# A change to a kernel

A Trainium2 kernel in Tile for eight cores. Each change is traced through the code before it is run; then its result is given, and at the end why.

## The inputs

From the reference program:

~~~python
kernel_name = 'mk_conv_preact_d2_conv_nchw256_r4_3fde74'
~~~

The reference program's inputs, by name, type and shape, before any split over the cores:

~~~text
x: bfloat16 [32, 64, 56, 56]
L0_conv_w1: bfloat16 [32, 32, 3, 3]
L0_conv_w2: bfloat16 [32, 32, 3, 3]
L0_conv_g1: bfloat16 [32]
L0_conv_b1: bfloat16 [32]
L0_conv_g2: bfloat16 [64]
L0_conv_b2: bfloat16 [64]
L0_conv_g3: bfloat16 [32]
L0_conv_b3: bfloat16 [32]
L1_conv_dw_w: bfloat16 [64, 1, 3, 3]
L1_conv_dw_b: bfloat16 [64]
L1_conv_om_w: bfloat16 [216, 64]
L1_conv_om_b: bfloat16 [216]
L1_conv_vp_w: bfloat16 [64, 64]
L1_conv_vp_b: bfloat16 [64]
L1_conv_op_w: bfloat16 [64, 64]
~~~

## The kernel

This version passes the check below. Parts that the changes do not touch are left out, as marked.

~~~python
import numpy as np
import ml_dtypes
import concourse.bass as bass
import concourse.tile as tile
from concourse import mybir
from concourse.kernels.custom_comms.mesh import tile_mesh_allgather_device
from concourse.libnrt import PhysicalAddress
from concourse.replica_groups import get_dma_mask_from_physical, logical_to_physical_core_id
BF = mybir.dt.bfloat16
F32 = mybir.dt.float32
A = mybir.AluOpType
AF = mybir.ActivationFunctionType
ET = mybir.EngineType
GROUPS = [list(range(8))]
NPIX = 3136
EPS = 1e-5
CHUNKS = [[(0, 1), (1, 2), (3, 2), (5, 2)], [(0, 2), (2, 2), (4, 1), (5, 1), (6, 1)]]
SEM = (0, 0, 1, 1, 2, 3, 4, 5, 6)
PAIRS = {1: 0, 3: 2}
PAD = 58
PW = 56 + 2 * PAD
ROWS = (0, 9, 17, 25, 33, 41, 49, 56)
IDX = (0, 3, 4, 5, 8)
def input_shard_spec():
    return {"x": (("core_a", "core_b", "hbm"), None, None, None)}
def _consts():
    p = np.arange(128)
# ... lines 28 to 42 left out
    for qq in range(2):
        sel = n[:, None] == (2 * qq + mt)[None, :]
        mats.append(sel & (ca[:, None] == mc[None, :]))
        mats.append(sel & (cb[:, None] == mc[None, :]))
        mats.append(sel & (2 * ia[:, None] == mc[None, :]))
        mats.append(sel & (2 * ib[:, None] + 1 == mc[None, :]))
        mats.append(sel & (o4[:, None] == mc[None, :]))
    cb16 = np.concatenate([x.astype(np.float64) for x in mats], 1)
    o = np.arange(32)
# ... lines 52 to 60 left out
    cs = np.concatenate([x.astype(np.float64) for x in (ra, rb, r20, r21, sa, sb, s4)], 1)
    return cf, cb16.astype(ml_dtypes.bfloat16), cs.astype(ml_dtypes.bfloat16)
def kernel(tc, ins, outs):
    nc = tc.nc
    V, S, T, G = nc.vector, nc.scalar, nc.tensor, nc.gpsimd
# ... lines 66 to 72 left out
    lands = [[nc.dram_tensor(f"land{q}{k}", [8, 128, 8 * R * 56], BF) for k, (_, R) in enumerate(CHUNKS[q])] for q in range(2)]
    vds = [nc.dram_tensor(f"vpad{q}", [2, 60, 60 * 64], BF) for q in range(2)]
    def tt(o, a, b, op):
        V.tensor_tensor(out=o, in0=a, in1=b, op=op)
    def stt(o, a, s_, b, op0, op1):
        V.scalar_tensor_tensor(out=o, in0=a, scalar=s_, in1=b, op0=op0, op1=op1)
    with tc.tile_pool(name="const", bufs=1) as cp:
        CF = cp.tile([128, 256], F32, name="CF")
        CB = cp.tile([128, cb_np.shape[1]], BF, name="CB")
        CS = cp.tile([32, cs_np.shape[1]], BF, name="CS")
        PAIR, MSUM = CF[:, 0:128], CF[:, 128:256]
        ID = CB[:, 0:128]
        MASK = CB[:, 128:192]
        I2 = CB[:, 192:256]
        def PM(q, i):
            o = 256 + (q * 5 + i) * 128
            return CB[:, o : o + 128]
        DG = cp.tile([128, 9, 64], BF, name="DG")
        PAR = cp.tile([128, 8], F32, name="PAR")
        WOM = cp.tile([65, 3, 9, 8], BF, name="WOM")
        WV = cp.tile([128, 2, 8, 8], BF, name="WV")
        VB = cp.tile([1, 8, 8, 8], BF, name="VB")
        ONES = cp.tile([1, 128], BF, name="ONES")
        OPT = cp.tile([128, 2, 64], BF, name="OPT")
        DWB = cp.tile([128, 1], F32, name="DWB")
        HALF = cp.tile([128, 2, 2], F32, name="HALF")
        Xg = [cp.tile([128, 58, 60], BF, name=f"Xg{q}") for q in range(2)]
        Xn = [cp.tile([128, NPIX], BF, name=f"Xn{q}") for q in range(2)]
        Oq = [cp.tile([65, 49, 128], BF, name=f"O{q}") for q in range(2)]
        Vq = [cp.tile([128, 11, 704], BF, name="V0"), None]
        sSs = [cp.tile([128, 8, 64], BF, name=f"sS{i}") for i in range(2)]
        VBB = cp.tile([128, 64], F32, name="VBB")
        vss = {}
        FL = cp.tile([128, 9], F32, name="FL")
        FLS = cp.tile([128, 1], F32, name="FLS")
        FLA = cp.tile([128, 8], F32, name="FLA")
        ONEF = cp.tile([128, 1], F32, name="ONEF")
        FLJ = cp.tile([1, 8], F32, name="FLJ")
        FLI = cp.tile([1, 1], mybir.dt.int32, name="FLI")
        with tc.tile_pool(name="ph1", bufs=1) as pp, tc.tile_pool(name="tmp", bufs=2) as tp:
            W1a = pp.tile([128, 9, 64], BF, name="W1a")
            W1b = pp.tile([128, 9, 64], BF, name="W1b")
            W2a = pp.tile([128, 9, 64], BF, name="W2a")
            W2b = pp.tile([128, 9, 64], BF, name="W2b")
            Xa = pp.tile([128, NPIX], BF, name="Xa")
            Xb = pp.tile([128, NPIX], BF, name="Xb")
            w1s = pp.tile([32, 288], BF, name="w1s")
            w2s = pp.tile([32, 288], BF, name="w2s")
# ... lines 121 to 124 left out
            nc.gpsimd.dma_start(out=CB[:, 0:256], in_=cb_d[:, 0:256])
            for i, (Xt, base) in enumerate(((Xa, 0), (Xb, 16))):
                for c0, c1 in ((0, 1344), (1344, 3136)):
                    for d in range(2):
                        b0 = base + 8 * (d if i == 0 else 1 - d)
                        (nc.sync, nc.scalar)[d].dma_start(out=Xt[64 * d : 64 * d + 64, c0:c1], in_=xv[:, b0 : b0 + 8, c0:c1])
            ld = nc.sync.dma_start
            ld(out=w2s[:], in_=ins["L0_conv_w2"][:, :, :, :].rearrange("o i a b -> o (i a b)"))
            par = pp.tile([32, 8], BF, name="par")
# ... lines 134 to 137 left out
            omw = pp.tile([108, 2, 64], BF, name="omw")
            ld(out=omw[:], in_=ins["L1_conv_om_w"][:, :].rearrange("(s p) c -> p s c", s=2))
            omb = pp.tile([65, 216], BF, name="omb")
            ld(out=omb[64:65, :], in_=ins["L1_conv_om_b"][:].unsqueeze(0))
            vpw = pp.tile([64, 64], BF, name="vpw")
            ld(out=vpw[:], in_=ins["L1_conv_vp_w"][:, :])
            vpb = pp.tile([1, 64], BF, name="vpb")
            ld(out=vpb[:], in_=ins["L1_conv_vp_b"][:].unsqueeze(0))
            opw = pp.tile([64, 64], BF, name="opw")
            ld(out=opw[:], in_=ins["L1_conv_op_w"][:, :])
            dww = pp.tile([128, 9], BF, name="dww")
            dwb = pp.tile([128, 1], BF, name="dwb")
# ... lines 150 to 154 left out
            Sa = pp.tile([128, 58, 58], BF, name="Sa")
            Sb = pp.tile([128, 58, 58], BF, name="Sb")
# ... lines 157 to 162 left out
            def rpow(o, i, e):
                w = i.shape[1]
                V.tensor_scalar(out=o, in0=i, scalar1=EPS, scalar2=None, op0=A.add)
                G.tensor_tensor(out=o, in0=o, in1=HALF[:, 0 if e < 0 else 1, 0:w], op=A.pow)
            L1 = pp.tile([32, 9, 2, 4, 2, 8], BF, name="L1")
            L2 = pp.tile([32, 2, 9, 4, 2, 8], BF, name="L2")
# ... lines 169 to 173 left out
            def build(wps, dst, halves):
                p1 = wps.tile([128, 8, 64], F32, tag="wp1", bufs=2, name="wp1")
                p2 = wps.tile([128, 64], F32, tag="wp2", bufs=1, name="wp2")
                for t in range(9):
                    for d in range(2):
                        lt, r = halves(d, t)
                        o_ = p1[64 * d : 64 * d + 64, t, :] if t < 8 else p2[64 * d : 64 * d + 64, :]
                        T.matmul(o_, lhsT=lt, rhs=CS[:, r * 64 : r * 64 + 64], start=True, stop=True)
                V.tensor_tensor(out=dst[:, 0:8, :], in0=p1[:], in1=MASK.unsqueeze(1).to_broadcast([128, 8, 64]), op=A.mult)
                V.tensor_tensor(out=dst[:, 8, :], in0=p2[:], in1=MASK, op=A.mult)
            def l1(t, h):
                return L1[:, t, h].rearrange("o n q j -> o (n q j)")
            def l2(ab, t):
                return L2[:, ab, t].rearrange("o n q j -> o (n q j)")
            with tc.tile_pool(name="wps", bufs=1, space=bass.MemoryType.PSUM) as wps:
                build(wps, W1a, lambda d, t: (l1(t, d), 0))
                build(wps, W1b, lambda d, t: (l1(t, 1 - d), 1))
            NM = pp.tile([128, 2, 2], F32, name="NM")
            GS = pp.tile([128, 4], F32, name="GS")
            MG = pp.tile([128, 2], F32, name="MG")
            VG = pp.tile([128, 2], F32, name="VG")
            RG = pp.tile([128, 2], F32, name="RG")
            RI = pp.tile([128, 2], F32, name="RI")
            NEGM = pp.tile([128, 2], F32, name="NEGM")
            BS = pp.tile([128, 4], F32, name="BS")
            with tc.tile_pool(name="gps", bufs=1, space=bass.MemoryType.PSUM) as gps:
                jb = tp.tile([128, 1344], BF, tag="jb", bufs=1, name="jb")
                for i, Xt in enumerate((Xa, Xb)):
                    S.activation(out=jb[:], in_=Xt[:, 1792:3136], func=AF.Identity, scale=1.0 / NPIX, accum_out=BS[:, i : i + 1])
                    S.activation(out=jb[:], in_=Xt[:, 1792:3136], func=AF.Square, scale=1.0 / 56.0, accum_out=BS[:, 2 + i : 3 + i])
                for i, Xt in enumerate((Xa, Xb)):
                    nb = 4
                    bs = tp.tile([128, 7, 6], F32, tag="bs", name="bs")
# ... lines 207 to 213 left out
                gp = gps.tile([128, 4], F32, name="gp")
# ... lines 215 to 224 left out
            def sgn(St, k, src, bias, scale=1.0):
                S.activation(out=St[:, 1 + ROWS[k] : 1 + ROWS[k + 1], 1:57], in_=src.rearrange("p (y w) -> p y w", w=56), func=AF.Sign, bias=bias, scale=scale)
            RS = [slice(56 * ROWS[k], 56 * ROWS[k + 1]) for k in range(7)]
            for k in range(7):
                for i, (Xt, St) in enumerate(((Xa, Sa), (Xb, Sb))):
                    sgn(St, k, Xt[:, RS[k]], NEGM[:, i : i + 1])
            X1 = pp.tile([128, NPIX], F32, name="X1")
            X1b = pp.tile([128, NPIX], BF, name="X1b")
            AC = pp.tile([128, 3, 7], F32, name="AC")
            ST = pp.tile([128, 8], F32, name="ST")
            ALL = pp.tile([128, 8, 8], F32, name="ALL")
            tmp = pp.tile([128, 8], F32, name="tmp8")
            DM = pp.tile([128, 2], F32, name="DM")
            opp = pp.tile([64, 8, 8], BF, name="opp")
            dwf = pp.tile([128, 9], F32, name="dwf")
            Z = pp.tile([64, 960], BF, name="Z")
# ... lines 241 to 260 left out
            for q in range(2):
                for t in range(2):
                    for r0 in (0, 58):
                        ld(out=vds[q][t, r0 : r0 + 2, :].rearrange("r (a b) -> (r a) b", b=960), in_=Z[0:8, :])
                    flat = vds[q][t].rearrange("r c -> (r c)")
                    side = flat[1 * 3840 + 58 * 64 : 1 * 3840 + 58 * 64 + 57 * 3840].rearrange("(r c) -> r c", c=3840)[:, 0:256]
                    ld(out=side, in_=Z[0:57, 0:256])
            def prep_stats():
                tt(DM[:], NM[:, :, 0], MG[:], A.subtract)
                tt(ST[:, 2:3], DM[:, 0:1], RG[:, 0:1], A.mult)
                tt(ST[:, 1:2], DM[:, 1:2], RG[:, 1:2], A.mult)
                tt(tmp[:, 0:2], DM[:], DM[:], A.mult)
                tt(tmp[:, 0:2], tmp[:, 0:2], NM[:, :, 1], A.add)
                tt(tmp[:, 0:2], tmp[:, 0:2], RG[:], A.mult)
                tt(ST[:, 5:6], tmp[:, 0:1], RG[:, 0:1], A.mult)
                tt(ST[:, 4:5], tmp[:, 1:2], RG[:, 1:2], A.mult)
                tt(RM[:], RG[:], MG[:], A.mult)
            def prep_w2(wps):
                build(wps, W2a, lambda d, t: (l2(0, t), 2 + d))
                build(wps, W2b, lambda d, t: (l2(1, t), 2 + (1 - d)))
                pq = wps.tile([128, 8], F32, tag="wp2", bufs=1, name="pq")
                for lo, hi, sc in ((0, 1, 256), (1, 2, 384), (2, 4, 256), (4, 5, 384), (6, 8, 512)):
                    T.matmul(pq[:, lo:hi], lhsT=CS[:, sc : sc + 128], rhs=par[:, lo:hi], start=True, stop=True)
                V.tensor_copy(out=PAR[:, 0:5], in_=pq[:, 0:5])
                V.tensor_copy(out=PAR[:, 6:8], in_=pq[:, 6:8])
            def prep_om(wps):
                po = wps.tile([64, 2, 108], BF, tag="wm", bufs=1, name="po")
                for s in range(2):
                    T.transpose(po[:, s, :], omw[:, s, :], ID[0:108, 0:108])
                for src, p0, p1_ in ((po[:].rearrange("p s c -> p (s c)"), 0, 64), (omb[64:65, :], 64, 65)):
                    sv = src.rearrange("p (g j) -> p j g", j=27)
                    V.tensor_copy(out=WOM[p0:p1_, 0], in_=sv[:, 0:18:2, :])
                    V.tensor_copy(out=WOM[p0:p1_, 1], in_=sv[:, 1:18:2, :])
                    V.tensor_copy(out=WOM[p0:p1_, 2], in_=sv[:, 18:27, :])
                for t in range(9):
                    V.tensor_scalar(out=DG[:, t, :], in0=I2, scalar1=dwf[:, t : t + 1], scalar2=None, op0=A.mult)
            def prep_proj(wps):
                pv = wps.tile([64, 64], BF, tag="wm", bufs=1, name="pv")
# ... lines 299 to 302 left out
                pb = wps.tile([128, 64], F32, tag="wm", bufs=1, name="pb")
                T.matmul(pb[:], lhsT=ONES[:], rhs=vbv, start=True, stop=True)
                V.tensor_copy(out=VBB[:], in_=pb[:])
                pop = wps.tile([64, 64], BF, tag="wm", bufs=1, name="pop")
# ... lines 307 to 309 left out
            RM = pp.tile([128, 2], F32, name="RM")
            with tc.tile_pool(name="cps", bufs=4, space=bass.MemoryType.PSUM) as cps, tc.tile_pool(name="wps1", bufs=1, space=bass.MemoryType.PSUM) as wps:
# ... lines 312 to 315 left out
                def square1(s):
                    sq = tp.tile([128, 448], F32, tag="sq", name="sq")
                    S.activation(out=sq[:], in_=X1[:, 448 * s : 448 * s + 448], func=AF.Square, accum_out=AC[:, 1, s : s + 1])
                for s in range(7):
                    ps = cps.tile([128, 448], F32, tag="cv", name="ps")
# ... lines 321 to 325 left out
                    lk = tp.tile([128, 448], F32, tag="lk", name="lk")
                    S.mul(out=lk[:], in_=ps[:], mul=0.01)
                    V.scalar_tensor_tensor(out=X1[:, sl], in0=ps[:], scalar=1.0, in1=lk[:], op0=A.mult, op1=A.max, accum_out=AC[:, 0, s : s + 1])
                    jk = tp.tile([128, 448], F32, tag="jk", name="jk")
# ... lines 330 to 339 left out
            with tc.tile_pool(name="eps", bufs=1, space=bass.MemoryType.PSUM) as eps:
# ... lines 341 to 345 left out
                TT = pp.tile([128, 8], F32, name="TT")
                SA = pp.tile([128, 8], F32, name="SA")
                V.tensor_reduce(out=SA[:], in_=ALL[:].rearrange("p r f -> p f r"), op=A.add, axis=mybir.AxisListType.X)
                ep = eps.tile([128, 8], F32, name="ep")
                T.matmul(ep[:], lhsT=MSUM, rhs=SA[:], start=True, stop=True)
                V.tensor_copy(out=TT[:], in_=ep[:])
            c = lambda t_, i: t_[:, i : i + 1]
            D = pp.tile([128, 20], F32, name="D")
            KA, KX, GA, KB, GB, RAT, a1, s2b, cov, s2a, u0, u1, v1 = (c(D, i) for i in range(13))
            VE, SQ = D[:, 13:16], D[:, 16:19]
            g1, g2b, g2a, b2a, b2b, _, g3, b3 = (c(PAR, i) for i in range(8))
            def gpow(o, i):
                G.tensor_tensor(out=o, in0=i, in1=HALF[:, 0, 0 : i.shape[1]], op=A.pow)
# ... lines 359 to 374 left out
            U0 = tp.tile([128, 504], F32, tag="U", bufs=4, name="U")
# ... lines 376 to 384 left out
            def u3(k):
                if k > 0:
                    n = 56 * (ROWS[k + 1] - ROWS[k])
                    Us[k] = tp.tile([128, 504], F32, tag="U", bufs=4, name="U")
                    stt(Us[k][:, 0:n], X1[:, RS[k]], RAT, Xa[:, RS[k]], A.mult, A.add)
            def bin3(k):
                n = 56 * (ROWS[k + 1] - ROWS[k])
                sgn(Sb, k, Xb[:, RS[k]], GB, KB)
                sgn(Sa, k, Us[k][:, 0:n], GA, KX)
# ... lines 394 to 397 left out
            X4 = pp.tile([128, NPIX], BF, name="X4")
            AC4 = pp.tile([128, 2, 7], F32, name="AC4")
            ST4 = pp.tile([128, 2], F32, name="ST4")
            ALL4 = pp.tile([128, 8, 2], F32, name="ALL4")
            WR = [[pp.tile([128, 128], BF, name=f"WR{q}{i}") for i in range(4)] for q in range(2)]
            BH = pp.tile([128, 3, 2], BF, name="BH")
            def hilo(i, src):
                V.tensor_copy(out=BH[:, i, 0:1], in_=src)
                tt(BH[:, i, 1:2], src, BH[:, i, 0:1], A.subtract)
            def square4(s):
                sl = slice(448 * s, 448 * s + 448)
                sq = tp.tile([128, 448], F32, tag="sq", name="sq")
                if s % 2 == 0:
                    S.activation(out=sq[:], in_=X4[:, sl], func=AF.Square, accum_out=AC4[:, 1, s : s + 1])
                else:
                    V.scalar_tensor_tensor(out=sq[:], in0=X4[:, sl], scalar=1.0, in1=X4[:, sl], op0=A.mult, op1=A.mult, accum_out=AC4[:, 1, s : s + 1])
            def evac4(s, pss):
                sl = slice(448 * s, 448 * s + 448)
                lk = tp.tile([128, 448], F32, tag="lk", name="lk")
                S.copy(out=lk[:], in_=pss[1][:])
                tt(lk[:], pss[0][:], lk[:], A.add)
                V.scalar_tensor_tensor(out=X4[:, sl], in0=lk[:], scalar=0.01, in1=lk[:], op0=A.mult, op1=A.max, accum_out=AC4[:, 0, s : s + 1])
# ... lines 420 to 424 left out
            with tc.tile_pool(name="cps2", bufs=3, space=bass.MemoryType.PSUM) as cps:
                pss_s = []
                for s in range(7):
                    pss = [cps.tile([128, 448], F32, tag=f"cv{ab}", name=f"ps2{ab}") for ab in range(2)]
                    pss_s.append(pss)
                    for t in range(9):
                        dy, dx = t // 3, t % 3
                        for ab, (Wt, St) in enumerate(((W2a, Sa), (W2b, Sb))):
                            for g in range(2):
                                d = g if ab == 0 else 1 - g
                                T.matmul(pss[ab][64 * g : 64 * g + 64, :], lhsT=Wt[64 * d : 64 * d + 64, t, :], rhs=St[64 * d : 64 * d + 64, 8 * s + dy : 8 * s + dy + 8, dx : dx + 56], start=t == 0, stop=t == 8)
                    if s + 2 < 7:
# ... lines 437 to 455 left out
            A3 = pp.tile([128, 4], F32, name="A3")
            KQ = pp.tile([128, 2], F32, name="KQ")
            NM2 = cp.tile([128, 2, 2], F32, name="NM2")
            dps_cm = tc.tile_pool(name="dps", bufs=1, space=bass.MemoryType.PSUM)
            dps = dps_cm.__enter__()
            BANKS = {"acc": 4, "om": 2, "po": 1, "pt": 1}
            def bank(tag, shape, dt=F32):
                return dps.tile(shape, dt, tag=tag, bufs=BANKS[tag], name="b" + tag)
            psx = [[None] * 7, [None] * 7]
            def xmm(q, s, i):
                sl = slice(448 * s, 448 * s + 448)
                T.matmul(psx[q][s][:], lhsT=WR[q][i][:], rhs=(Xa, Xb, X1b, X4)[i][:, sl], start=i == 0, stop=i == 3)
            def xpre(s):
                psx[0][s] = bank(("acc", "acc", "acc", "acc", "om", "om", "po")[s], [128, 448])
                for i in range(3):
                    xmm(0, s, i)
            SA4 = pp.tile([128, 2], F32, name="SA4")
# ... lines 473 to 477 left out
            T4 = pp.tile([128, 2], F32, name="T4")
# ... lines 479 to 502 left out
            bss = [cp.tile([128, 7, 6], F32, name=f"bs{q}") for q in range(2)]
            def xevac(q, s):
                S.activation(out=Xn[q][:, 448 * s : 448 * s + 448], in_=psx[q][s][:], func=AF.Identity, bias=KQ[:, q : q + 1])
            def xstat(q, s):
                V.bn_stats(out=bss[q][:, s, :], in_=Xn[q][:, 448 * s : 448 * s + 448])
            GSQ = [cp.tile([128, 6], F32, name=f"gs{q}") for q in range(2)]
            def gn2a(q):
                gs = GSQ[q]
                V.bn_aggr(out=NM2[:, q, :], in_=bss[q][:].rearrange("p a b -> p (a b)"))
                V.tensor_copy(out=gs[:, 0:1], in_=NM2[:, q, 0:1])
                stt(gs[:, 1:2], gs[:, 0:1], gs[:, 0:1], NM2[:, q, 1:2], A.mult, A.add)
            def gn2b(q):
                gs = GSQ[q]
                gp = bank("pt", [128, 2])
                T.matmul(gp[:], lhsT=PAIR, rhs=gs[:, 0:2], start=True, stop=True)
                V.tensor_copy(out=gs[:, 2:4], in_=gp[:])
                tt(gs[:, 4:5], gs[:, 2:3], gs[:, 2:3], A.mult)
                stt(gs[:, 4:5], gs[:, 3:4], EPS, gs[:, 4:5], A.add, A.subtract)
                gpow(gs[:, 4:5], gs[:, 4:5])
            def gn2c(q):
                gs = GSQ[q]
                stt(gs[:, 5:6], gs[:, 2:3], -1.0, gs[:, 4:5], A.mult, A.mult)
                V.tensor_scalar(out=Xg[q][:, 1:57, 2:58], in0=Xn[q][:].rearrange("p (y w) -> p y w", w=56), scalar1=gs[:, 4:5], scalar2=gs[:, 5:6], op0=A.mult, op1=A.add)
            def value_mm(q, j4, eng, tag="om"):
                if j4 == 0:
                    vss[q] = cp.tile([112, 2, 30, 64], BF, tag="vs", name="vs")
                vs = vss[q]
                xin = Xg[q][:, 1:57, :].rearrange("p y (hf j) -> p (y hf) j", hf=2)
                nj = min(4, 30 - 4 * j4)
                ps = bank(tag, [128, 4, 2, 64])
                if eng is S:
                    T.matmul(ps[0:112, 0:nj], lhsT=ONES[:, 0:112], rhs=VB[:, 0 : 2 * nj].rearrange("p a c g -> p (a c g)"), start=True, stop=False)
                for j in range(nj):
                    T.matmul(ps[0:112, j], lhsT=xin[:, :, 4 * j4 + j], rhs=WV[:].rearrange("p t c g -> p (t c g)"), start=eng is V, stop=eng is V or j == nj - 1)
                o_ = vs[:, :, 4 * j4 : 4 * j4 + nj, :].rearrange("p t j c -> p j t c")
                if eng is S:
                    S.copy(out=o_, in_=ps[0:112, 0:nj])
                else:
                    tt(o_, ps[0:112, 0:nj], VBB[0:112, :].unsqueeze(1).unsqueeze(1).to_broadcast([112, nj, 2, 64]), A.add)
            def value_dma(q):
                vs, Vt = vss[q], Vq[q]
                for t in range(2):
                    for hf in range(2):
                        c0 = 2 - 2 * hf
                        nc.sync.dma_start(
                            out=vds[q][t, 2:58, 128 + hf * 28 * 64 : 128 + (hf + 1) * 28 * 64],
                            in_=vs[hf:112:2, t, c0 : c0 + 28].rearrange("p j c -> p (j c)"),
                        )
                for t in range(2):
                    for rb in range(8):
                        src = bass.AP(tensor=vds[q][t].tensor, offset=vds[q][t, 7 * rb, :].offset, ap=[[448, 8], [3840, 11], [1, 704]])
                        nc.sync.dma_start(out=Vt[64 * t + 8 * rb : 64 * t + 8 * rb + 8, :, :], in_=src)
            def dw_group(q, rp, engs, tag="om"):
                pss = [bank(tag, [128, 392]) for _ in range(2)]
                for tap in range(9):
                    dy, dx = tap // 3, tap % 3
                    for i in range(2):
                        rb = 2 * rp + i
                        for t in range(2):
                            T.matmul(pss[t][64 * i : 64 * i + 64, :], lhsT=DG[64 * t : 64 * t + 64, tap, :], rhs=Xg[q][64 * t : 64 * t + 64, 7 * rb + dy : 7 * rb + dy + 7, 1 + dx : 57 + dx], start=tap == 0, stop=tap == 8)
                for i in range(2):
                    rb = 2 * rp + i
                    for t in range(2):
                        o_ = Oq[q][0:64, :, 64 * t + 8 * rb : 64 * t + 8 * rb + 8].rearrange("p (y w) b -> p y b w", w=7)
                        i_ = pss[t][64 * i : 64 * i + 64, :].rearrange("p (y b w) -> p y b w", y=7, b=8)
                        if engs[t] is S:
                            S.activation(out=o_, in_=i_, func=AF.Identity, bias=DWB[64 * i : 64 * i + 64, :])
                        else:
                            engs[t].tensor_scalar(out=o_, in0=i_, scalar1=DWB[64 * i : 64 * i + 64, :], scalar2=None, op0=A.add)
            if True:
                for s in range(7):
                    xevac(0, s)
                    xstat(0, s)
                def xq1(s):
                    psx[1][s] = bank(("acc", "acc", "acc", "acc", "po", "acc", "acc")[s], [128, 448])
                    for i in range(4):
                        xmm(1, s, i)
                    xevac(1, s)
                gn2a(0)
                xq1(0)
                xq1(1)
                gn2b(0)
                xq1(2)
                xq1(3)
                gn2c(0)
                for i in range(4):
                    value_mm(0, 2 * i, V)
                    value_mm(0, 2 * i + 1, V)
                    if i < 3:
                        xq1(4 + i)
                    dw_group(0, i, (S, V), "acc")
                    for s in ((0, 1), (2, 3, 4), (5, 6), ())[i]:
                        xstat(1, s)
                value_dma(0)
                gn2a(1)
                gn2b(1)
            order_cm.__exit__(None, None, None)
        with tc.tile_pool(name="dcn", bufs=1) as dp, tc.tile_pool(name="dt", bufs=2) as dt_:
            Vq[1] = dp.tile([128, 11, 704], BF, name="V1")
            jobs = [(q, k, y0, R) for q in range(2) for k, (y0, R) in enumerate(CHUNKS[q])]
            NJ = len(jobs)
            OMs, Hs, Ps, ACC, OTs = {}, {}, {}, {}, {}
            def om_pair(ji, l, eng):
                q, kc, y0, R = jobs[ji]
                nl = 7 * R
                if l == 0:
                    OMs[ji] = dt_.tile([128, 27, nl, 8], BF, tag="OM", name="OM")
                OM = OMs[ji]
                w = min(2, nl - l)
                ps = bank("om", [128, 2, 216])
                for i in range(w):
                    T.matmul(ps[:, i, :], lhsT=Oq[q][:, 7 * y0 + l + i, :], rhs=WOM[:].rearrange("p a k g -> p (a k g)"), start=True, stop=True)
                o_, i_ = OM[:, :, l : l + w, :].rearrange("p k l g -> p l k g"), ps[:, 0:w, :].rearrange("p l (k g) -> p l k g", g=8)
                if eng is S:
                    S.copy(out=o_, in_=i_)
                else:
                    V.tensor_copy(out=o_, in_=i_)
            def hat_pieces(ji, eng=None):
                q, kc, y0, R = jobs[ji]
                f = 56 * R
                def view():
                    if ji not in Hs:
                        Hs[ji] = dt_.tile([128, 3, 2, 9 * f], BF, tag="H", bufs=2, name="H")
                    return Hs[ji][:].rearrange("p r t k -> p r (t k)"), OMs[ji][:, 0:18].rearrange("p k l g -> p (k l g)")
                def h1():
                    hv, omf = view()
                    S.activation(out=hv[:, 1], in_=omf, func=AF.Abs)
                def h4():
                    hv, omf = view()
                    S.activation(out=hv[:, 1], in_=hv[:, 1], func=AF.Identity, scale=-1.0, bias=ONEF[:])
                def h0():
                    hv, omf = view()
                    if eng is None:
                        S.activation(out=hv[:, 0], in_=omf, func=AF.Relu, scale=-1.0)
                    else:
                        eng.tensor_scalar(out=hv[:, 0], in0=omf, scalar1=-1.0, scalar2=0.0, op0=A.mult, op1=A.max)
                def h2():
                    hv, omf = view()
                    if eng is None:
                        S.activation(out=hv[:, 2], in_=omf, func=AF.Relu)
                    else:
                        eng.tensor_scalar(out=hv[:, 2], in0=omf, scalar1=0.0, scalar2=None, op0=A.max)
                return (h1, h0, h2) if eng is not None else (h1, h0, h2, h4)
            def far(ji):
                f = 56 * jobs[ji][3]
                jk = dt_.tile([128, 18 * f], BF, tag="jk", bufs=1, name="jk")
                S.activation(out=jk[:], in_=Hs[ji][:, 1].rearrange("p t k -> p (t k)"), func=AF.Relu, scale=-1.0, accum_out=FL[:, ji : ji + 1])
            def hats(ji, eng=None):
                for fn in hat_pieces(ji, eng):
                    fn()
            def coefs(ji):
                q, kc, y0, R = jobs[ji]
                f = 56 * R
                us = R / 2.0
                OM, H = OMs[ji], Hs[ji]
                mk = OM[:, 18:27].rearrange("p k l g -> p (k l g)")
                hv = H[:].rearrange("p r t k -> p r (t k)")
                P = dt_.tile([128, 3, 3, 3, 3 * f], BF, tag="P", name="P")
                HM = dt_.tile([128, 3, 9 * f], BF, tag="HM", bufs=1, name="HM")
                Pf = P[:].rearrange("p r dy s k -> p (r dy) (s k)")
                Pg = Pf.rearrange("p a (i f) -> p a i f", f=f)
                Ps[ji] = Pg
                def pk(r):
                    tt(
                        P[:, r].rearrange("p dy s k -> p s dy k"),
                        HM[:, r, :].rearrange("p (dy k) -> p dy k", dy=3).unsqueeze(1).to_broadcast([128, 3, 3, 3 * f]),
                        H[:, :, 1, :].rearrange("p s (dy k) -> p s dy k", dy=3),
                        A.mult,
                    )
                def by(d0, d1, s0, s1, i0, i1, st):
                    tt(Pg[:, d0:d1, i0:i1:st, :], Pg[:, d0:d1, i0:i1:st, :], Pg[:, s0:s1, i0:i1:st, :], A.add)
                L = [] if ji >= 3 else [(0.6, lambda: V.tensor_scalar(out=hv[:, 1], in0=hv[:, 1], scalar1=-1.0, scalar2=1.0, op0=A.mult, op1=A.add))]
                L.append((1.6, lambda: tt(HM[:], H[:, :, 0, :], mk.unsqueeze(1).to_broadcast([128, 3, 9 * f]), A.mult)))
                L += [(1.6, lambda r=r: pk(r)) for r in range(3)]
                L.append((1.1, lambda: tt(Pf[:, :, 3 * f : 5 * f], Pf[:, :, 3 * f : 5 * f], Pf[:, :, f : 3 * f], A.add)))
                L.append((1.1, lambda: tt(Pf[:, :, 4 * f : 6 * f], Pf[:, :, 4 * f : 6 * f], Pf[:, :, 6 * f : 8 * f], A.add)))
                for a_ in ((3, 5, 1, 3), (4, 6, 6, 8)):
                    for b_, w in (((0, 9, 4), 0.4), ((3, 6, 2), 0.3)):
                        L.append((w, lambda a_=a_, b_=b_: by(*a_, *b_)))
                return [(d * us, fn) for d, fn in L]
            def epilogue(ji, cc):
                q, kc, y0, R = jobs[ji]
                accs = ACC[ji]
                xnv = Xn[q][:].rearrange("p (b y w) -> p b y w", y=7, w=56)
                sTs = {}
                def e1(r):
                    if r == 0:
                        OTs[ji] = dt_.tile([128, 8, R, 56], BF, tag="OT", name="OT")
                    S.copy(out=sSs[r][:, 0:7, :].rearrange("p a b -> p (a b)"), in_=accs[r][:])
                def e2(r):
                    pt = bank("pt", [128, 4, 128], BF)
                    for i in range(4):
                        T.transpose(pt[:, i, :], sSs[r][:, 2 * i : 2 * i + 2, :].rearrange("p a b -> p (a b)"), ID)
                    sTs[r] = dt_.tile([128, 4, 128], BF, tag="sT", name="sT")
                    S.copy(out=sTs[r][:], in_=pt[:])
                def e3(r):
                    po = bank("po", [128, 7, 64])
                    T.matmul(po[:], lhsT=ID, rhs=xnv[:, :, y0 + r, :].rearrange("p b (c w) -> p w b c", w=7), start=True, stop=False)
                    for t in range(2):
                        for l2_ in range(2):
                            ns = 4 - l2_
                            T.matmul(po[64 * t : 64 * t + 64, l2_:7:2, :], lhsT=OPT[:, l2_, :], rhs=sTs[r][:, 0:ns, 64 * t : 64 * t + 64], start=False, stop=(l2_ == 1))
                    S.copy(out=OTs[ji][:, :, r, :].rearrange("p b (c w) -> p w b c", w=7), in_=po[:].rearrange("p w (b c) -> p w b c", b=8))
                first = {a: b for b, a in PAIRS.items()}
                def send():
                    OT = OTs[ji]
                    land = lands[q][kc]
                    otf = OT[:].rearrange("p b r w -> p (b r w)")
                    ov = out[:, :, :, :].rearrange("(k q t) c (b y) w -> q k (t c) b y w", q=2, t=2, b=8)[q]
                    sem = cc.sems[SEM[ji]]
                    for arm in tc.SwitchCoreId([ET.Pool, ET.SP], n=128):
                        rank = arm.logical % 8
                        base = arm.logical - rank
                        phys = [logical_to_physical_core_id(base + r_, arm.node_id_4) for r_ in range(8)]
                        if rank == 0:
                            cc.wait_entry_barrier(synchronizes=[land[:]])
                            tot = sum(bin(get_dma_mask_from_physical(phys[r_], phys[0])).count("1") for r_ in range(1, 8))
                            if ji in first:
                                cc.wait_inc(sem, 2 * tot, acquire=[land[:], lands[0][first[ji]][:]])
                            elif ji not in PAIRS:
                                cc.wait_inc(sem, tot, acquire=[land[:]])
                            nc.sync.dma_start(out=ov[0][:, :, y0 : y0 + R, :], in_=OT[:])
                            nc.sync.dma_start(out=ov[1:8][:, :, :, y0 : y0 + R, :].rearrange("k c b y w -> k c b (y w)"), in_=land[1:8].rearrange("k c (b m) -> k c b m", b=8))
                        else:
                            pa = PhysicalAddress.from_phys(phys[0], node_id=arm.node_id_4)
                            cc.remote_dma(land[rank], otf, remote_sem=sem, pid=pa.pnc, routing_id=pa.rid, dma_engine_mask=get_dma_mask_from_physical(phys[rank], phys[0]))
                st = [lambda r=r: e1(r) for r in range(R)] + [lambda r=r: e2(r) for r in range(R)] + [lambda r=r: e3(r) for r in range(R)]
                return st, send
            def period(ji, cl, side):
                q, kc, y0, R = jobs[ji]
                Pg = Ps[ji]
                Vr = Vq[q][:].rearrange("p r (w c g) -> p r w c g", c=8, g=8)
                ACC[ji] = accs = [bank("acc", [128, 448]) for _ in range(R)]
                C = sum(d for d, _ in cl)
                dv, dg = 0.1 + 0.24 * R, 0.1 + 0.87 * R
                npool = 8 if ji == 0 else int((C + 25 * dv) / (dv + dg))
                nd = 25 - npool
                state = {"n": 0}
                def prod(eng, ip):
                    d = state["n"]
                    state["n"] += 1
                    Dy, Dx = d // 5, d % 5
                    pr = dt_.tile([128, R, 7, 8, 8], BF, tag=f"pr{ip}", bufs=(5, 3)[ip], name="pr")
                    cfv = Pg[:, IDX[Dy], IDX[Dx], :].rearrange("p (r w g) -> p r w g", r=R, w=7).unsqueeze(3).to_broadcast([128, R, 7, 8, 8])
                    eng.tensor_tensor(out=pr[:], in0=Vr[:, y0 + Dy : y0 + Dy + R, Dx : Dx + 7], in1=cfv, op=A.mult)
                    for r in range(R):
                        T.matmul(accs[r][:], lhsT=ID, rhs=pr[:, r].rearrange("p w c g -> p (w c g)"), start=d == 0, stop=d == 24)
                ev = []
                t, ct, ci = 0.0, 0.0, 0
                for i in range(nd):
                    t += dv
                    ev.append((t, lambda: prod(V, 0)))
                    while ci < len(cl) and (i == nd - 1 or ct + 0.5 * cl[ci][0] <= 1.1 * C * (i + 1) / nd):
                        t += cl[ci][0]
                        ct += cl[ci][0]
                        ev.append((t, cl[ci][1]))
                        ci += 1
                ev += [(dg * (j + 1), lambda: prod(G, 1)) for j in range(npool)]
                ev += side
                for _, fn in sorted(ev, key=lambda e: e[0]):
                    fn()
            def flag():
                ps = bank("om", [128, 8])
                T.matmul(ps[0:1, :], lhsT=ONEF[:], rhs=FLA[:], start=True, stop=True)
                S.activation(out=FLJ[:], in_=ps[0:1, :], func=AF.Identity, accum_out=FLS[0:1, :])
                S.activation(out=FLI[:], in_=FLS[0:1, :], func=AF.Sign)
            with tc.collective(replica_groups=GROUPS, shared_outs=[l_[:] for ls in lands for l_ in ls] + [FLA[:]], sems=8, alternate_barrier_sems=True) as cc:
              with tc.manual_schedule(engines={ET.PE, ET.DVE, ET.Activation, ET.Pool, ET.SP}):
                for l in range(0, 7 * jobs[0][3], 2):
                    om_pair(0, l, (S, V)[(l // 2) % 2])
                hats(0, V)
                cl = coefs(0)
                for l in range(0, 7 * jobs[1][3], 2):
                    om_pair(1, l, S)
                for _, fn in cl[:2]:
                    fn()
                gn2c(1)
                for _, fn in cl[2:5]:
                    fn()
                hats(1, V)
                for _, fn in cl[5:]:
                    fn()
                dw_group(1, 0, (S, S), "acc")
                dw_group(1, 1, (S, S), "om")
                for ji in range(NJ):
                    R = jobs[ji][3]
                    side = []
                    if ji > 0:
                        st, send = epilogue(ji - 1, cc)
                        dt = 1.4 if R == 2 else 0.7
                        for i, fn in enumerate(st):
                            side.append((0.3 + dt * i, fn))
                        if ji - 1 in PAIRS.values():
                            held = send
                        else:
                            if ji - 1 in PAIRS:
                                side.append((0.3 + dt * (len(st) + 0.4), held))
                            side.append((0.3 + dt * (len(st) + 0.5), send))
                    if ji + 2 < NJ:
                        t0, dt = (0.5, 0.9) if ji == 0 else (1.0, 1.4)
                        for i, l in enumerate(range(0, 7 * jobs[ji + 2][3], 2)):
                            side.append((t0 + dt * i, lambda l=l, ji=ji: om_pair(ji + 2, l, S)))
                        hp = hat_pieces(ji + 2, V if ji == 0 else None)
                        if ji == 0:
                            side.append((8.9, lambda: far(0)))
                        elif ji == 1:
                            side.append((10.9, lambda: far(1)))
                        for i, fn in enumerate(hp):
                            side.append(((9.0, 9.1, 9.2)[i] if ji == 0 else 11.0 + 1.7 * i, fn))
                    if ji > 0 and ji + 1 < NJ:
                        side.append((3.0, lambda ji=ji: far(ji + 1)))
                    if ji == 0:
                        for i in range(4):
                            side.append((9.5 + 1.2 * i, lambda i=i: value_mm(1, i, S)))
                    if ji == 1:
                        for i in range(4):
                            side.append((0.4 + 1.4 * i, lambda i=i: value_mm(1, 4 + i, S)))
                        side.append((7.0, lambda: value_dma(1)))
                        side.append((8.0, lambda: dw_group(1, 2, (S, S))))
                        side.append((12.0, lambda: dw_group(1, 3, (S, S))))
                    if ji == NJ - 2:
                        side.append((5.0, lambda: V.tensor_reduce(out=FLS[:], in_=FL[:], op=A.add, axis=mybir.AxisListType.X)))
                        side.append((5.01, lambda: cc.remote_dma_broadcast_einops(FLA[:], FLS[:], remote_sem=cc.sems[7], repeat="R p f -> S p (R f)")))
                    if ji == NJ - 1:
                        side.append((5.0, lambda: cc.wait_inc(cc.sems[7], 16, acquire=[FLA[:]])))
                        side.append((5.5, flag))
                    period(ji, coefs(ji + 1) if ji + 1 < NJ else [], side)
                st, send = epilogue(NJ - 1, cc)
                for fn in st:
                    fn()
                send()
        def slow():
            vbig = nc.dram_tensor("vbig", [2, PW, PW * 64], BF)
            red = nc.dram_tensor("red", [1, 256], F32)
            kdr = nc.dram_tensor("kdr", [1, 1], F32)
            mine = nc.dram_tensor("mine", [2, 128, NPIX], BF)
            every = nc.dram_tensor("every", [8, 2, 128, NPIX], BF)
            NK = 9 * 392
            with tc.tile_pool(name="slow", bufs=1) as sp:
                OMF = sp.tile([128, 27, 49, 8], F32, name="OMF")
                HY = sp.tile([128, NK], F32, name="HY")
                HX = sp.tile([128, NK], F32, name="HX")
                CO = sp.tile([128, 392], F32, name="CO")
                VD = sp.tile([128, 7, 448], BF, name="VD")
                SA_ = sp.tile([128, NPIX], F32, name="SACC")
                DYT = sp.tile([128, 1], F32, name="DYT")
                DXT = sp.tile([128, 1], F32, name="DXT")
                MX = sp.tile([128, 2], F32, name="MX")
                MR = sp.tile([1, 256], F32, name="MR")
                KI = sp.tile([1, 1], mybir.dt.int32, name="KI")
                KF = sp.tile([1, 2], F32, name="KF")
                KB_ = sp.tile([128, 1], F32, name="KB_")
                sT = sp.tile([128, 4, 128], BF, name="sTs")
                py = OMF[:, 0:9].rearrange("p k l g -> p (k l g)")
                px = OMF[:, 9:18].rearrange("p k l g -> p (k l g)")
                mk = OMF[:, 18:27].rearrange("p k l g -> p (k l g)")
                pyx = OMF[:, 0:18].rearrange("p k l g -> p (k l g)")
                Zb = HY[:].bitcast(BF)
                for q in range(2):
                    V.memset(HY[:], 0.0)
                    flat = vbig[:, :, :].rearrange("t r c -> (t r c)").rearrange("(i p c) -> i p c", p=128, i=8)
                    for i in range(8):
                        nc.sync.dma_start(out=flat[i], in_=Zb[:, 0 : 2 * PW * PW // 16])
                    nc.sync.dma_start(out=vbig[:, PAD : PAD + 56, PAD * 64 : (PAD + 56) * 64], in_=vds[q][:, 2:58, 128 : 128 + 3584])
                    for l in range(49):
                        ps = bank("om", [128, 216])
                        T.matmul(ps[:], lhsT=Oq[q][:, l, :], rhs=WOM[:].rearrange("p a k g -> p (a k g)"), start=True, stop=True)
                        V.tensor_copy(out=OMF[:, :, l, :], in_=ps[:].rearrange("p (k g) -> p k g", g=8))
                    for k in range(9):
                        for i, d in ((k, k // 3 - 1), (9 + k, k % 3 - 1)):
                            if d:
                                V.tensor_scalar(out=OMF[:, i], in0=OMF[:, i], scalar1=float(d), scalar2=None, op0=A.add)
                    V.tensor_reduce(out=MX[:, 0:1], in_=pyx, op=A.max, axis=mybir.AxisListType.X)
                    V.tensor_reduce(out=MX[:, 1:2], in_=pyx, op=A.min, axis=mybir.AxisListType.X)
                    V.tensor_scalar(out=MX[:, 1:2], in0=MX[:, 1:2], scalar1=-1.0, scalar2=None, op0=A.mult)
                    nc.sync.dma_start(out=red[:, :].rearrange("o (p f) -> (o p) f", f=2), in_=MX[:])
                    nc.sync.dma_start(out=MR[:], in_=red[:, :])
                    V.tensor_reduce(out=KF[:, 0:1], in_=MR[:], op=A.max, axis=mybir.AxisListType.X)
                    V.tensor_scalar(out=KI[:], in0=KF[:, 0:1], scalar1=56.0, scalar2=1.5, op0=A.min, op1=A.add)
                    V.tensor_scalar(out=KF[:, 1:2], in0=KI[:], scalar1=-1.0, scalar2=None, op0=A.mult)
                    nc.sync.dma_start(out=kdr[:, :], in_=KF[:, 1:2])
                    nc.sync.dma_start(out=KB_[:], in_=kdr[0:1, :].to_broadcast([128, 1]))
                    kv = nc.values_load(KI[:], min_val=1, max_val=PAD)
                    V.memset(SA_[:], 0.0)
                    V.tensor_copy(out=DYT[:], in_=KB_[:])
                    with tc.For_i(PAD - kv, PAD + 1 + kv, 1) as iy:
                        V.tensor_scalar(out=HY[:], in0=py, scalar1=DYT[:], scalar2=None, op0=A.subtract)
                        S.activation(out=HY[:], in_=HY[:], func=AF.Abs)
                        V.tensor_scalar(out=HY[:], in0=HY[:], scalar1=-1.0, scalar2=1.0, op0=A.mult, op1=A.add)
                        stt(HY[:], HY[:], 0.0, mk, A.max, A.mult)
                        V.tensor_copy(out=DXT[:], in_=KB_[:])
                        with tc.For_i(PAD - kv, PAD + 1 + kv, 1) as ix:
# ... lines 895 to 912 left out
                    OTF = VD[:].rearrange("p r c -> p (r c)").rearrange("p (b r w) -> p b r w", b=8, r=7)
# ... lines 914 to 936 left out
~~~

## The check

Each version is built for the chip and then run in the instruction-level simulator with its race detector on. The run must end, and the outputs must be finite and agree with the reference within bounds. A version can fail by a data race, a semaphore race, a deadlock, NaN or inf, wrong values, a read of memory that it has not written, or a refusal by the build. The simulator fills memory that was never written with NaN and refuses most reads of bytes that still belong to an earlier tile. Tile gives a tile its slot at its first write; tiles of one tag take their slots in the order in which the code first writes them, while other ready work may be reordered; a deadlock over slots is found when the kernel is built. The race detector takes semaphore waits and drains, with what follows from them, as order. Queue order serves between TensorE's matmuls and transposes, except in the row-tile case below; on another engine it does not order a compute instruction's write after an earlier compute instruction's read, whatever the distance. It also counts as data races, when nothing orders them, two engines on one PSUM bank and 32-partition quadrant, reads included; two matmuls from different row tiles of one tiling mode into one bank and quadrant; and two Pool instructions in which different Q7 cores both read or both write the same 16 partitions, the cores being counted from each operand's start partition. A wait on an engine's compute instruction covers its earlier compute instructions. Most reads of SBUF or PSUM bytes last written under another tensor's name are refused, padding included.

## Change 1, to the kernel above

~~~diff
--- before.py
+++ after.py
@@ -642,7 +642,7 @@
                         S.activation(out=hv[:, 2], in_=omf, func=AF.Relu)
                     else:
                         eng.tensor_scalar(out=hv[:, 2], in0=omf, scalar1=0.0, scalar2=None, op0=A.max)
-                return (h1, h0, h2) if eng is not None else (h1, h0, h2, h4)
+                return (h1, h0, h2) if ji < 4 else (h1, h0, h2, h4)
             def far(ji):
                 f = 56 * jobs[ji][3]
                 jk = dt_.tile([128, 18 * f], BF, tag="jk", bufs=1, name="jk")
@@ -671,7 +671,7 @@
                     )
                 def by(d0, d1, s0, s1, i0, i1, st):
                     tt(Pg[:, d0:d1, i0:i1:st, :], Pg[:, d0:d1, i0:i1:st, :], Pg[:, s0:s1, i0:i1:st, :], A.add)
-                L = [] if ji >= 3 else [(0.6, lambda: V.tensor_scalar(out=hv[:, 1], in0=hv[:, 1], scalar1=-1.0, scalar2=1.0, op0=A.mult, op1=A.add))]
+                L = [] if ji >= 4 else [(0.6, lambda: V.tensor_scalar(out=hv[:, 1], in0=hv[:, 1], scalar1=-1.0, scalar2=1.0, op0=A.mult, op1=A.add))]
                 L.append((1.6, lambda: tt(HM[:], H[:, :, 0, :], mk.unsqueeze(1).to_broadcast([128, 3, 9 * f]), A.mult)))
                 L += [(1.6, lambda r=r: pk(r)) for r in range(3)]
                 L.append((1.1, lambda: tt(Pf[:, :, 3 * f : 5 * f], Pf[:, :, 3 * f : 5 * f], Pf[:, :, f : 3 * f], A.add)))
@@ -735,7 +735,7 @@
                 ACC[ji] = accs = [bank("acc", [128, 448]) for _ in range(R)]
                 C = sum(d for d, _ in cl)
                 dv, dg = 0.1 + 0.24 * R, 0.1 + 0.87 * R
-                npool = 8 if ji == 0 else int((C + 25 * dv) / (dv + dg))
+                npool = 13 if ji == 0 else int((C + 25 * dv) / (dv + dg))
                 nd = 25 - npool
                 state = {"n": 0}
                 def prod(eng, ip):
@@ -799,27 +799,30 @@
                                 side.append((0.3 + dt * (len(st) + 0.4), held))
                             side.append((0.3 + dt * (len(st) + 0.5), send))
                     if ji + 2 < NJ:
-                        t0, dt = (0.5, 0.9) if ji == 0 else (1.0, 1.4)
-                        for i, l in enumerate(range(0, 7 * jobs[ji + 2][3], 2)):
-                            side.append((t0 + dt * i, lambda l=l, ji=ji: om_pair(ji + 2, l, S)))
+                        R2 = jobs[ji + 2][3]
+                        t0, dt = (0.4, 0.9) if ji == 0 else (0.4, 1.1)
+                        npair = (7 * R2 + 1) // 2
+                        for i in range(npair):
+                            side.append((t0 + dt * i, lambda l=2 * i, ji=ji: om_pair(ji + 2, l, S)))
+                        th = t0 + dt * npair
                         hp = hat_pieces(ji + 2, V if ji == 0 else None)
-                        if ji == 0:
-                            side.append((8.9, lambda: far(0)))
-                        elif ji == 1:
-                            side.append((10.9, lambda: far(1)))
+                        if ji < 2:
+                            side.append((th - 0.01, lambda ji=ji: far(ji)))
                         for i, fn in enumerate(hp):
-                            side.append(((9.0, 9.1, 9.2)[i] if ji == 0 else 11.0 + 1.7 * i, fn))
+                            side.append((th + (0.1 if ji == 0 else 0.9 * R2) * i, fn))
                     if ji > 0 and ji + 1 < NJ:
-                        side.append((3.0, lambda ji=ji: far(ji + 1)))
+                        side.append((15.0 if R == 2 else 7.0 if ji < NJ - 2 else 2.0, lambda ji=ji: far(ji + 1)))
                     if ji == 0:
+                        side.append((10.0, lambda: dw_group(1, 2, (S, S))))
+                    if ji == 1:
+                        side.append((5.5, lambda: dw_group(1, 3, (S, S))))
+                    if ji == 2:
                         for i in range(4):
-                            side.append((9.5 + 1.2 * i, lambda i=i: value_mm(1, i, S)))
-                    if ji == 1:
+                            side.append((9.0 + 2.2 * i, lambda i=i: value_mm(1, i, S)))
+                    if ji == 3:
                         for i in range(4):
-                            side.append((0.4 + 1.4 * i, lambda i=i: value_mm(1, 4 + i, S)))
+                            side.append((1.0 + 1.5 * i, lambda i=i: value_mm(1, 4 + i, S)))
                         side.append((7.0, lambda: value_dma(1)))
-                        side.append((8.0, lambda: dw_group(1, 2, (S, S))))
-                        side.append((12.0, lambda: dw_group(1, 3, (S, S))))
                     if ji == NJ - 2:
                         side.append((5.0, lambda: V.tensor_reduce(out=FLS[:], in_=FL[:], op=A.add, axis=mybir.AxisListType.X)))
                         side.append((5.01, lambda: cc.remote_dma_broadcast_einops(FLA[:], FLS[:], remote_sem=cc.sems[7], repeat="R p f -> S p (R f)")))
~~~

### Trace

1. The diff, hunk by hunk.
 - `hat_pieces`: the return now goes by `ji < 4` instead of `eng`. Touches tag "H" (2 slots) and whether `h4` runs.
 - `coefs`: the affine on `hv[:, 1]` is now present for `ji < 4` (before, `ji < 3`).
 - `period`: `npool` for job 0 goes from 8 to 13. Tags "pr0" (5) and "pr1" (3).
 - Side list: new times for `om_pair` (bank "om", tag "OM"), `far` (tag "jk", `FL`) and hats. New names `R2`, `npair`, `th`.
 - `dw_group(1, 2)` moves to period 0 and `dw_group(1, 3)` to 5.5 within period 1 (bank "om", `Oq[1]`).
 - `value_mm(1, 0..3)` moves to period 2, `value_mm(1, 4..7)` and `value_dma(1)` to period 3 (tag "vs", `vds[1]`, `V1`).

2. Jobs from `CHUNKS`: 0..3 are q=0 with R=1,2,2,2; 4..8 are q=1 with R=2,2,1,1,1; NJ=9.
 Is `1-|o|` applied exactly once for every job?
 Jobs 0, 1: `hats(0, V)` and `hats(1, V)` give (h1,h0,h2), and `coefs` adds the affine. Job 2: `hat_pieces(2, V)`, same. Job 3: `hat_pieces(3, None)` formerly ended in `h4`; now `ji < 4` drops it and `L = [] if ji >= 4` supplies the affine. Jobs 4..8: `h4` runs and `coefs` has none. Once each. With `eng` None, h0 and h2 for job 3 stay on ScalarE, and only the affine moves to VectorE: bf16 SBUF in place over the same pattern, which is legal.

3. `far(ji)` takes `Relu` of minus `Hs[ji][:, 1]`, so it must follow the affine in code order. When does it run?
 `far(0)`: period 0 at th-0.01; `coefs(0)` ran wholly before the periods. `far(1)`: period 1; `coefs(1)` went in period 0, all of it, because `i == nd - 1` empties `cl` at the latest.
 `far(2)`: period 1 at 15.0, in the period of `coefs(2)`. There dv=0.58, C=0.6+1.6+4.8+1.1+1.1+1.4=10.6, npool=int(25.1/2.42)=10, nd=15. At i=0 the test is 0.3 <= 1.1*10.6/15=0.78, so the affine is at about 1.18, before 15.0.
 `far(3)` in period 2 has the same numbers, so it too follows the new affine. `far(4)` to `far(8)` read values finished by `h4` one period earlier. The different engines meet through tracked tiles, so Tile places the waits.

4. Slots of "H" (2). Can a new H be first written while an access to the old one still stands later in the code, which would be a slot cycle?
 H2 needs H0's slot in period 0: R2=2, npair=7, th=0.4+6.3=6.7; `far(0)` at 6.69 comes first, and `coefs(0)` is past.
 H3 needs H1's in period 1: th=0.4+7.7=8.1; `far(1)` at 8.09 precedes, and `coefs(1)` was in period 0.
 H4 in period 2 needs H2's: `far(2)` and `coefs(2)` were in period 1. H5 in period 3 needs H3's: period 2. H6 in period 4 needs H4's: `far(4)` in period 3. H7 in period 5 and H8 in period 6 need H5 and H6, last used in periods 4 and 5. Every last reader precedes its successor's first write.

5. `om_pair` loop: `npair = (7 * R2 + 1) // 2` is 7 for R2=2 (l=0..12) and 4 for R2=1 (l=0..6, the last with w=1). That is the same set as `range(0, 7 * R, 2)`. The last pair in period 0 is at 5.8, under h1's 6.7; in period 1 it is at 7.0, under 8.1; for R2=1, 3.7 is under 4.8. All of OM is written before a hat reads it.
 OM slots (2): OM2 starts in period 0 after `coefs(0)`'s `HM` line, and OM3 in period 1 after `coefs(1)`. The earlier start (0.4) crosses no remaining reader.
 The lambda binds `l=2 * i` and `ji`, and `far` binds `ji=ji`. No late-binding slip.

6. `Oq[1]`: `om_pair(4, ...)` first reads it in period 2, all 128 columns of `Oq[q][:, 7 * y0 + l + i, :]`. Are all eight rb written?
 `dw_group(1, rp)` fills rb 2rp and 2rp+1. rp 0 and 1 are before the periods, rp 2 at 10.0 of period 0, rp 3 at 5.5 of period 1. Columns 64t+8rb for rb 0..7, t 0..1 make 128, all ahead of period 2. `Xg[1]` comes from `gn2c(1)`, earlier still. Row 64 of `Oq` is filled in lines left out, which the diff does not touch.
 The group takes both "om" banks; matmuls into `pss[t]` use only row tile t, so two row tiles never share a bank within a group. The group is one unbroken call, and both tiles are read by ScalarE inside it, so the next "om" user waits on those reads.

7. Value of q=1. `value_mm(1, 0)` in period 2 creates `vss[1]` in the single "vs" slot; `vss[0]`'s last reader is `value_dma(0)`, before the periods. Calls j4=0..3 fall in period 2 (9.0 to 15.6), and 4..7 at 1.0, 2.5, 4.0, 5.5 of period 3, with nj=2 for the last. 7*4+2=30 columns, complete before `value_dma(1)` at 7.0.
 `V1` is first read by `prod` in period 4, through `Vq[q]` with q=1. Written one period before. `Vq[1]` was bound before the loop, and `Xg[1]` still holds the group-normalised data.
 Each `value_mm` finishes its "om" bank in one call: ones-row matmul with start, then nj matmuls, then `S.copy`. No partial sum is left open for the moved `dw_group` to disturb.

8. `value_dma(1)` on the sync queue now comes after the first sends. Could it hang the cores against each other?
 `send` for jobs 0 and 1 goes out in period 2 (`held`, then `send`). Rank 0 may stop at `cc.wait_inc(sem, 2 * tot, ...)` until the other seven send, and its value DMA waits behind that. The others' sends need their own jobs 0 and 1 and the entry barrier, nothing that rank 0 makes in period 3. The flag broadcast is in period 7 and its wait in period 8. No cycle. Counts per semaphore do not change, since `SEM`, `PAIRS` and the `send` bodies are untouched.
 Other DMAs on SP after a switch already exist inside later arms and in `slow`, so its tracking must carry across switches there as well.

9. `npool = 13`, nd=12: 13 + 12 = 25 events, `state["n"]` runs 0 to 24, so `start` falls on d=0 and `stop` on d=24. dv=0.34, dg=0.97. `cl` for `coefs(1)` is emptied at i=10. Each product allocates, multiplies and feeds the matmul in one call, so three "pr1" slots recycle in code order. GpSimd reads SBUF operands only (`Vr`, `Pg`, `pr`); no PSUM. Contention with VectorE over the shared port costs time, as the Trainium skill's SBUF page says (an exclusive lock), not correctness.

10. `FL`: the reduce is in period 7 at 5.0. `far(8)` is in period 7 with R=1 and ji=7, so the branch `ji < NJ - 2` is false and the time is 2.0, before 5.0. `far(7)` is in period 6 at 7.0. All nine columns are written exactly once, with no NaN left. "jk" has one slot, used by ScalarE alone. The acc banks: at most 2+2 of 4, unchanged. No tile grows, so SBUF and PSUM sums stand.

11. Weighing. No slot, ordering or coverage fault appears. The riskiest new access is `far(3)` on an H that is no longer finished by `h4`; the affine at the head of `coefs(3)`, near 1.18 against 15.0, closes it. Next is the later `value_dma(1)`, closed by `prod` reading `V1` only from period 4. What remains is unseen builder behaviour with plain SP DMAs after a core switch. Forecast: it passes.

Verdict before the run: it passes the check (chance of passing: 87 in 100).

### Result

The version passed the check.

## Why change 1 passed

A near version read memory that it had not written, or went out of bounds:

~~~text
concourse.bass_interp.WorkerFailure: Worker process crashed during simulation: 2 (exit code 1), 3 (exit code 1), 4 (exit code 1), 6 (exit code 1), 7 (exit code 1), 8 (exit code 1)
Worker 2 raised RuntimeError: Attempt to read data for sbuf tensor FL_119 (id: 28) accessed memory that's partially uninitialized
(The other workers' errors are in this exception's `raised`, and on stderr.)
~~~

From that version to this one:

~~~diff
--- before.py
+++ after.py
@@ -812,5 +812,5 @@
                             side.append((th + (0.1 if ji == 0 else 0.9 * R2) * i, fn))
                     if ji > 0 and ji + 1 < NJ:
-                        side.append((15.0 if R == 2 else 7.0, lambda ji=ji: far(ji + 1)))
+                        side.append((15.0 if R == 2 else 7.0 if ji < NJ - 2 else 2.0, lambda ji=ji: far(ji + 1)))
                     if ji == 0:
                         side.append((10.0, lambda: dw_group(1, 2, (S, S))))
~~~

The easiest place to break is the flag chain. In period 7, `V.tensor_reduce(out=FLS[:], in_=FL[:], ...)` stands at 5.0 and reads all nine columns of `FL`, while the last column comes from `far(8)` in the same period: `ji + 1 < NJ` still holds at ji=7.

Events are traced in sorted time. In the near version jobs 7 and 8 have R=1, so `far(8)` stood at 7.0, after the reduce, and column 8 had no writer ahead of the read. The message names the tensor `FL_119` as partially uninitialized; that column 8 is the missing part follows from the code. The rule that refuses the read is the check's, over never-written memory. Here `7.0 if ji < NJ - 2 else 2.0` puts `far(8)` at 2.0, ahead of 5.0. The kernel before the change used 3.0, which also stood ahead. Columns 0 to 7 come in period 6 or earlier.

The other moves hold too. Job 3 loses `h4` but gains the affine of `coefs(3)`, at about 1.18 in period 2, ahead of `far(3)` at 15.0. `dw_group(1, 3)` ends the filling of rows 0 to 63 of `Oq[1]` in period 1, before `om_pair(4, ...)`. `value_dma(1)` fills `V1` in period 3, before period 4 reads it.

On a chip. No chip run of this version is shown, and a pass in the simulator leaves that open.

The trace in hindsight. Step 10 decided it: `far(8)` at 2.0 precedes the reduce at 5.0, and all nine `FL` columns have a writer. Step 11 ranked `far(3)` first, but the near run broke at the line step 10 had closed.

Step 8 has one false statement: "Rank 0 may stop at `cc.wait_inc(sem, 2 * tot, ...)`". That call only declares the count and executes nothing; what waits is the later `nc.sync.dma_start` that reads `land[1:8]`. The value DMA behind it on SP can still be delayed, and the absence of a cycle stands.

The pass settles, in the simulator, the doubt over plain SP DMAs after a core switch. Step 6 left row 64 of `Oq` to lines left out.

To carry over. When a change retimes events that are sorted by a time key, check for each reduce over a whole tile that every column's writer sorts ahead of it, above all the last job's writer in the same period, and with the short job's numbers.
